# Start-up order of the tensor engine: array warm-up, later vector turn, and query-constant matmuls moved among the row transposes and folds

A Trainium2 kernel in raw Bass, reviewed for correctness before it was run.

## The reference

~~~python
import numpy as np
import jax
import jax.numpy as jnp
def _softmax(x, axis=-1):
    return jax.nn.softmax(x, axis=axis)
def _gelu(x):
    return jax.nn.gelu(x, approximate=True)
def _silu(x):
    return jax.nn.silu(x)
def _sigmoid(x):
    return jax.nn.sigmoid(x)
def _layernorm(x, axis=-1, eps=1e-05):
    m = jnp.mean(x, axis=axis, keepdims=True)
    v = jnp.var(x, axis=axis, keepdims=True)
    return (x - m) / jnp.sqrt(v + eps)
def _scatter_add(tgt, idx, src, axis=0):
    return tgt.at[idx].add(src)
def _segment_sum(src, seg, n):
    return jax.ops.segment_sum(src, seg, n)
kernel_name = 'mk_perceiver_d1_seqx_r2_9a9650'
def setup_inputs(seed: int=0):
    np.random.seed(seed)
    _w = jnp.asarray
    def _rec_inputs():
        import jax
        import jax.numpy as jnp
        _rk = jax.random.key(seed)
        x = -0.0003929 + 0.9999 * jax.random.normal(jax.random.fold_in(_rk, 1), (16, 64, 512), jnp.float32)
        _lenS = 64 - jax.random.randint(jax.random.fold_in(_rk, 7), (16,), 0, max(1, 64 // 4) + 1, jnp.int32)
        _lenS2 = 1601 - jax.random.randint(jax.random.fold_in(_rk, 8), (16,), 0, max(1, 1601 // 4) + 1, jnp.int32)
        _ctx_768P = jax.random.normal(jax.random.fold_in(_rk, 11), (16, 16, 384), jnp.float32)
        _ctx_768c = jax.random.dirichlet(jax.random.fold_in(_rk, 511), 0.3 * jnp.ones((16,), jnp.float32), (16, 1601))
        _ctx_768t = jnp.einsum('bsk,bkd->bsd', _ctx_768c, _ctx_768P)
        _ctx_768t = _ctx_768t * jax.lax.rsqrt(jnp.mean(jnp.square(_ctx_768t)) + 1e-12) * 0.953939
        ctx_768 = -7.36909e-05 + 0.999899 * (_ctx_768t + 0.3 * jax.random.normal(jax.random.fold_in(_rk, 611), (16, 1601, 384), jnp.float32))
        return (x, ctx_768)
    x, ctx_768 = _rec_inputs()
    def _L0_xattn_setup():
        import jax, jax.numpy as jnp
        import numpy as np
        EPS = 1e-05
        def layernorm(x, g, b):
            mu = jnp.mean(x, axis=-1, keepdims=True)
            var = jnp.mean(jnp.square(x - mu), axis=-1, keepdims=True)
            return (x - mu) * jax.lax.rsqrt(var + EPS) * g + b
        key = jax.random.key(seed)
        ks = jax.random.split(key, 12)
        B, L1, L2 = (8, 1024, 1024)
        D1, D2, E = (512, 384, 512)
        s1, s2, se = (D1 ** (-0.5), D2 ** (-0.5), E ** (-0.5))
        return {'modality1': jax.random.normal(ks[0], (B, L1, D1), jnp.float32), 'modality2': jax.random.normal(ks[1], (B, L2, D2), jnp.float32), 'ln1_g': jnp.ones((D1,), jnp.float32), 'ln1_b': jnp.zeros((D1,), jnp.float32), 'ln2_g': jnp.ones((D2,), jnp.float32), 'ln2_b': jnp.zeros((D2,), jnp.float32), 'Wq': jax.random.normal(ks[2], (D1, E), jnp.float32) * s1, 'bq': jax.random.normal(ks[3], (E,), jnp.float32) * 0.01, 'Wk': jax.random.normal(ks[4], (D2, E), jnp.float32) * s2, 'bk': jax.random.normal(ks[5], (E,), jnp.float32) * 0.01, 'Wv': jax.random.normal(ks[6], (D2, E), jnp.float32) * s2, 'bv': jax.random.normal(ks[7], (E,), jnp.float32) * 0.01, 'Wo': jax.random.normal(ks[8], (E, D1), jnp.float32) * se, 'bo': jax.random.normal(ks[9], (D1,), jnp.float32) * 0.01}
    _L0_xattn_all = _L0_xattn_setup()
    _L0_xattn_in = {k: v for k, v in _L0_xattn_all.items() if k in ('ln1_g', 'ln1_b', 'ln2_g', 'ln2_b', 'Wq', 'bq', 'Wk', 'bk', 'Wv', 'bv', 'Wo', 'bo')}
    del _L0_xattn_all
    def _L0_attn_setup():
        import jax, jax.numpy as jnp
        import numpy as np
        import math
        B, L, HID, H = (4, 512, 512, 16)
        DH = HID // H
        MAX_SEQ = 512
        key = jax.random.key(seed)
        ks = jax.random.split(key, 6)
        s = 0.02
        return {'x': jax.random.normal(ks[0], (B, L, HID), jnp.float32), 'Wq': jax.random.normal(ks[1], (HID, HID), jnp.float32) * s, 'bq': jnp.zeros((HID,), jnp.float32), 'Wk': jax.random.normal(ks[2], (HID, HID), jnp.float32) * s, 'bk': jnp.zeros((HID,), jnp.float32), 'Wv': jax.random.normal(ks[3], (HID, HID), jnp.float32) * s, 'bv': jnp.zeros((HID,), jnp.float32), 'Wo': jax.random.normal(ks[4], (HID, HID), jnp.float32) * s, 'bo': jnp.zeros((HID,), jnp.float32), 'rel_emb': jax.random.normal(ks[5], (2 * MAX_SEQ - 1, DH), jnp.float32) * s}
    _L0_attn_all = _L0_attn_setup()
    _L0_attn_in = {k: v for k, v in _L0_attn_all.items() if k in ('Wq', 'bq', 'Wk', 'bk', 'Wv', 'bv', 'Wo', 'bo', 'rel_emb')}
    del _L0_attn_all
    def _L0_ffn_setup():
        import jax, jax.numpy as jnp
        import numpy as np
        EMB = 512
        FF = 4 * EMB
        def _ternary(w):
            scale = jnp.maximum(jnp.mean(jnp.abs(w)), 1e-08)
            w_t = jnp.clip(jnp.round(w / scale), -1.0, 1.0)
            return w + jax.lax.stop_gradient(w_t - w)
        key = jax.random.key(seed)
        kx, k1, k2, kb1, kb2 = jax.random.split(key, 5)
        x = jax.random.normal(kx, (4, 1024, EMB), dtype=jnp.float32)
        lim1 = 1.0 / np.sqrt(EMB)
        lim2 = 1.0 / np.sqrt(FF)
        W1 = jax.random.uniform(k1, (FF, EMB), jnp.float32, -lim1, lim1)
        b1 = jax.random.uniform(kb1, (FF,), jnp.float32, -lim1, lim1)
        W2 = jax.random.uniform(k2, (EMB, FF), jnp.float32, -lim2, lim2)
        b2 = jax.random.uniform(kb2, (EMB,), jnp.float32, -lim2, lim2)
        return {'x': x, 'W1': W1, 'b1': b1, 'W2': W2, 'b2': b2}
    _L0_ffn_all = _L0_ffn_setup()
    _L0_ffn_in = {k: v for k, v in _L0_ffn_all.items() if k in ('W1', 'b1', 'W2', 'b2')}
    del _L0_ffn_all
    return {'x': x, 'ctx_768': ctx_768, 'L0_xattn_ln1_g': _L0_xattn_in['ln1_g'], 'L0_xattn_ln1_b': _L0_xattn_in['ln1_b'], 'L0_xattn_ln2_g': _L0_xattn_in['ln2_g'], 'L0_xattn_ln2_b': _L0_xattn_in['ln2_b'], 'L0_xattn_Wq': _L0_xattn_in['Wq'], 'L0_xattn_bq': _L0_xattn_in['bq'], 'L0_xattn_Wk': _L0_xattn_in['Wk'], 'L0_xattn_bk': _L0_xattn_in['bk'], 'L0_xattn_Wv': _L0_xattn_in['Wv'], 'L0_xattn_bv': _L0_xattn_in['bv'], 'L0_xattn_Wo': _L0_xattn_in['Wo'], 'L0_xattn_bo': _L0_xattn_in['bo'], 'L0_attn_Wq': _L0_attn_in['Wq'], 'L0_attn_bq': _L0_attn_in['bq'], 'L0_attn_Wk': _L0_attn_in['Wk'], 'L0_attn_bk': _L0_attn_in['bk'], 'L0_attn_Wv': _L0_attn_in['Wv'], 'L0_attn_bv': _L0_attn_in['bv'], 'L0_attn_Wo': _L0_attn_in['Wo'], 'L0_attn_bo': _L0_attn_in['bo'], 'L0_attn_rel_emb': _L0_attn_in['rel_emb'], 'L0_ffn_W1': _L0_ffn_in['W1'], 'L0_ffn_b1': _L0_ffn_in['b1'], 'L0_ffn_W2': _L0_ffn_in['W2'], 'L0_ffn_b2': _L0_ffn_in['b2']}
def reference(x, ctx_768, L0_xattn_ln1_g, L0_xattn_ln1_b, L0_xattn_ln2_g, L0_xattn_ln2_b, L0_xattn_Wq, L0_xattn_bq, L0_xattn_Wk, L0_xattn_bk, L0_xattn_Wv, L0_xattn_bv, L0_xattn_Wo, L0_xattn_bo, L0_attn_Wq, L0_attn_bq, L0_attn_Wk, L0_attn_bk, L0_attn_Wv, L0_attn_bv, L0_attn_Wo, L0_attn_bo, L0_attn_rel_emb, L0_ffn_W1, L0_ffn_b1, L0_ffn_W2, L0_ffn_b2):
    import jax
    import jax.numpy as jnp
    def _L0_xattn_ref(modality1, modality2, ln1_g, ln1_b, ln2_g, ln2_b, Wq, bq, Wk, bk, Wv, bv, Wo, bo):
        import jax, jax.numpy as jnp
        import numpy as np
        EPS = 1e-05
        def layernorm(x, g, b):
            mu = jnp.mean(x, axis=-1, keepdims=True)
            var = jnp.mean(jnp.square(x - mu), axis=-1, keepdims=True)
            return (x - mu) * jax.lax.rsqrt(var + EPS) * g + b
        E = Wq.shape[1]
        scaling = E ** (-0.5)
        x1 = layernorm(modality1, ln1_g, ln1_b)
        x2 = layernorm(modality2, ln2_g, ln2_b)
        q = x1 @ Wq + bq
        k = x2 @ Wk + bk
        v = x2 @ Wv + bv
        scores = jnp.einsum('bqe,bke->bqk', q, k) * scaling
        attn = jax.nn.softmax(scores, axis=-1)
        ctx = jnp.einsum('bqk,bke->bqe', attn, v)
        return ctx @ Wo + bo
    def _L0_attn_ref(x, Wq, bq, Wk, bk, Wv, bv, Wo, bo, rel_emb):
        import jax, jax.numpy as jnp
        import numpy as np
        import math
        B, L, HID, H = (4, 512, 512, 16)
        DH = HID // H
        MAX_SEQ = 512
        b, l, hid = x.shape
        dh = rel_emb.shape[1]
        h = hid // dh
        max_seq = (rel_emb.shape[0] + 1) // 2
        def heads(y):
            return y.reshape(b, l, h, dh).transpose(0, 2, 1, 3)
        q = heads(x @ Wq + bq)
        k = heads(x @ Wk + bk)
        v = heads(x @ Wv + bv)
        scores = jnp.einsum('bhid,bhjd->bhij', q, k) / math.sqrt(dh)
        scores = jnp.clip(scores, -100000.0, 100000.0)
        pos_idx = jnp.arange(l)[:, None] - jnp.arange(l)[None, :] + max_seq - 1
        rel_pos = rel_emb[pos_idx]
        scores = scores + jnp.einsum('bhid,ijd->bhij', q, rel_pos)
        attn = jax.nn.softmax(scores, axis=-1)
        attn = attn / (attn.sum(axis=-1, keepdims=True) + 1e-08)
        ctx = jnp.einsum('bhij,bhjd->bhid', attn, v)
        ctx = ctx.transpose(0, 2, 1, 3).reshape(b, l, hid)
        return ctx @ Wo + bo
    def _L0_ffn_ref(x, W1, b1, W2, b2):
        import jax, jax.numpy as jnp
        import numpy as np
        EMB = 512
        FF = 4 * EMB
        def _ternary(w):
            scale = jnp.maximum(jnp.mean(jnp.abs(w)), 1e-08)
            w_t = jnp.clip(jnp.round(w / scale), -1.0, 1.0)
            return w + jax.lax.stop_gradient(w_t - w)
        h = jnp.einsum('bsd,fd->bsf', x, _ternary(W1)) + b1
        h = jax.nn.gelu(h, approximate=False)
        out = jnp.einsum('bsf,df->bsd', h, _ternary(W2)) + b2
        return out
    x = x + _L0_xattn_ref(_layernorm(x, axis=-1), ctx_768, L0_xattn_ln1_g, L0_xattn_ln1_b, L0_xattn_ln2_g, L0_xattn_ln2_b, L0_xattn_Wq, L0_xattn_bq, L0_xattn_Wk, L0_xattn_bk, L0_xattn_Wv, L0_xattn_bv, L0_xattn_Wo, L0_xattn_bo)
    x = x + _L0_attn_ref(_layernorm(x, axis=-1), L0_attn_Wq, L0_attn_bq, L0_attn_Wk, L0_attn_bk, L0_attn_Wv, L0_attn_bv, L0_attn_Wo, L0_attn_bo, L0_attn_rel_emb)
    x = x + _L0_ffn_ref(_layernorm(x, axis=-1), L0_ffn_W1, L0_ffn_b1, L0_ffn_W2, L0_ffn_b2)
    return x
_drawn_inputs = setup_inputs
def setup_inputs(seed=0):
    import zlib
    import numpy as np
    out = dict(_drawn_inputs(seed))
    spreads = {'L0_xattn_ln1_g': (1.0, 0.2),
     'L0_xattn_ln1_b': (0.0, 0.621),
     'L0_xattn_ln2_g': (1.0, 0.2),
     'L0_xattn_ln2_b': (0.0, 0.1),
     'L0_attn_bq': (0.0, 0.8),
     'L0_attn_bk': (0.0, 2.0),
     'L0_attn_bv': (0.0, 0.1),
     'L0_attn_bo': (0.0, 0.1)}
    factors = {'L0_xattn_bq': 37.261,
     'L0_xattn_bk': 64.0,
     'L0_xattn_bv': 7.594,
     'L0_xattn_bo': 7.241,
     'L0_attn_Wq': 8.0,
     'L0_attn_Wk': 8.0,
     'L0_attn_rel_emb': 8.0,
     'L0_ffn_b1': 50.597,
     'L0_ffn_b2': 64.0}
    for name, (base, spread) in spreads.items():
        noise = np.random.default_rng([zlib.crc32(name.encode()), seed]).standard_normal(out[name].shape)
        drawn = base * np.exp(spread * noise) if base else spread * noise
        out[name] = jnp.asarray(drawn.astype(out[name].dtype))
    for name, factor in factors.items():
        out[name] = (out[name] * factor).astype(out[name].dtype)
    return out
~~~

## The kernel before

This version passed the check below.

Parts that the change does not touch are left out, as marked.

~~~python
from contextlib import ExitStack
import concourse.bass as bass
from concourse import mybir
F32 = mybir.dt.float32
F16 = mybir.dt.float16
BF16 = mybir.dt.bfloat16
ALU = mybir.AluOpType
ACT = mybir.ActivationFunctionType
AX = mybir.AxisListType
P = 128
def build_program(nc, A, out):
    B, L, D = A["x"].shape
    _, S, DC = A["ctx_768"].shape
    E = A["L0_xattn_Wq"].shape[1]
    ROWS = B * L
    NT = ROWS // P
    KD, KC, KE = D // P, DC // P, E // P
    FT = S // P
    TAIL = S - FT * P
    NJ = FT + 1
    NP = B // 2
    CH = 4
    NCH = (NJ + CH - 1) // CH
    NL = (NJ + 1) // 2
    LEAD = 5
    NK = FT * P + TAIL
    SCALE = float(E) ** -0.5
    EPS = 1e-5
    ctx = ExitStack()
    with ctx:
        def sb(name, shape, dt=F32):
            return ctx.enter_context(nc.sbuf_tensor(name, shape, dt))
        def sem(name):
            return ctx.enter_context(nc.semaphore(name))
        bank = [ctx.enter_context(nc.psum_tensor(f"bank{i}", [P, 512], F32)) for i in range(2)]
        s_ps = ctx.enter_context(nc.psum_tensor("s_ps", [P, 2048], F32))
        scores_ps = [s_ps[:, 0:1024], s_ps[:, 1024:2048]]
        u_ps = ctx.enter_context(nc.psum_tensor("u_ps", [P, 512], F32))
        max_ps = ctx.enter_context(nc.psum_tensor("max_ps", [P, 512], F32))
        ones_f = sb("ones_f", [P, P])
        ident_f = sb("ident_f", [P, P])
        ident_h = sb("ident_h", [P, P], F16)
        minus_half = sb("minus_half", [P, 16])
        x_sb = sb("x_sb", [P, NT, D])
        VEC = {}
        rows = 0
        for key, n in (("xattn_ln1_g", KD), ("xattn_ln1_b", KD), ("xattn_bq", KE), ("xattn_bk", KE),
                       ("xattn_ln2_g", KC), ("xattn_ln2_b", KC), ("xattn_bv", KE), ("attn_bq", KD),
                       ("attn_bk", KD), ("ffn_b1", A["L0_ffn_b1"].shape[0] // P)):
            VEC[key] = (rows, n)
            rows += n
        NVEC = rows
        vec = sb("vec", [P, NVEC])
        vec_s = sb("vec_s", [P, NVEC])
        def cols(key, c):
            return vec_s[:, VEC[key][0] + c:VEC[key][0] + c + 1]
        def col(key, c):
            return vec[:, VEC[key][0] + c:VEC[key][0] + c + 1]
        yT_all = sb("yT_all", [P, KD, ROWS])
        cT = yT_all[:, 0:KC, :]
        t_vec = sb("t_vec", [P, KE])
        u_const = sb("u_const", [P, KC])
        c_const = sb("c_const", [P, 1])
        cq = sb("cq", [P, NT])
        sv_vec = sb("sv_vec", [P, KE])
        AREA = 174 * 1024 - 64
        area = sb("area", [P, AREA // 4])
        def carve(at, shape, dt=F32):
# ... lines 69 to 74 left out
            v = v if dt == F32 else v.bitcast(dt)
            if len(shape) > 2:
                letters = "abcde"[:len(shape) - 1]
                v = v.rearrange(f"p ({' '.join(letters)}) -> p {' '.join(letters)}", **{l: n for l, n in zip(letters[1:], shape[2:])})
            return v, at + (size + 3) // 4 * 4
# ... lines 80 to 82 left out
        wqT, at = carve(at, [P, KE, D])
        wkT, at = carve(at, [P, KE, DC + 1])
        wqk, at = carve(at, [P, KD, DC + 1])
        xwo, _ = carve(0, [P, KE, D])
        xwv, _ = carve(KD * E * 4, [P, KC, E])
        wvT, _ = carve((KD + KC) * E * 4, [P, KE, DC])
        DENSE_KEPT = at
        vec_rows, _ = carve(at, [NVEC, P])
        xwvo, at = carve(at, [P, KC, D])
        ln_st, ln_at = carve(at, [P, NT, 6])
# ... lines 93 to 97 left out
        F = A["L0_ffn_b1"].shape[0]
        KF = F // P
        H = D // A["L0_attn_rel_emb"].shape[1]
        DH = D // H
        HC = P // DH
        HP = H // 2
        REL = 2 * L
        MAXP = (A["L0_attn_rel_emb"].shape[0] + 1) // 2
# ... lines 106 to 112 left out
        DENSE_BIG = at
        WPIECE = 4 * F // 4
# ... lines 115 to 120 left out
        a_sb, at = carve(at, [P, KC, ROWS])
        raw = pair([P, 2, NJ, DC])
        y, _ = carve(at - 2 * NJ * DC * 4, [P, NT, D])
        xT = pair([P, 2, KC, CH * P])
        yw, _ = carve(at - 2 * KC * CH * P * 4, [P, D])
        pb, at = carve(at, [P, NK])
        NS = 2 * NJ
# ... lines 128 to 140 left out
        NSLOT = ROWS // P
# ... lines 142 to 145 left out
        awo, at = carve(at, [P, KD, D])
        cnat, at = carve(at, [P, DC])
        assert at <= DENSE_KEPT
        at = DENSE_BIG
# ... lines 150 to 184 left out
        WSUM, WSCALE, WTHR, WNTHR, BMAX, FS, FINV, BEXP = 56, 28, 30, 32, 39, 40, 41, 42
        ksc = sm(48, KD)
        skew = nc.dram_tensor("skew", (P, H * REL), F32, kind="Internal").ap()
        ws, wr, ww = bank[0], bank[1], max_ps
        hbank = [s_ps[:, 512 * i:512 * (i + 1)] for i in range(HC)]
        gbank = [scores_ps[1][:, 0:512], scores_ps[1][:, 512:1024]]
        names = []
        names += ("consts_ready ident_ready padding_set vec_loaded vec_turned vec_ready wq_loaded "
                    "wk_loaded xvo_loaded").split()
        names += ("ln_stat ln_aggr ln_var ln_rstd ln_done xT_ready yT_out").split()
        names += ("query_weights_ps query_weights_out crow_ps cq_products cq_sums cq_ready folded_ps a_ready xvo_ps "
                    "xvo_taken").split()
        names += ("key_stats_done key_moments_done negmu_ready var_ready rstd_ready key_normed key_normed_v key_turned "
# ... lines 198 to 216 left out
        ctx_in = A["ctx_768"]
        tb = [s_ps[:, 512 * i:512 * (i + 1)] for i in range(4)]
        xb3 = [bank[0], bank[1], max_ps]
        OUT_S = 3 * KE
        OUT_T = OUT_S + KE
        OUT_C = OUT_T + KD + 2
        XVO_TURNED, XVO_ROW = KE, KE + KC + 1
        WO_OUT = KE
        EXTRA = {j: ("fold", j) for j in range(KC)}
        EXTRA |= {KC + i: ("xvo", i) for i in range(XVO_ROW + 1)}
        PT_USES = [(k, q, g) for k in range(NP + 2) for q, g in ((k - 1, 0), (k - 2, NCH), (k - 1, 1), (k - 1, 2), (k - 1, 3))
                   if 0 <= q < NP]
        PT_COUNT = {(q, g): i for i, (k, q, g) in enumerate(PT_USES)}
        FBANK = [wr, ww, wr, ww]
        TURN_AT = [{"k": [0], "relative": [1, 2], "values": [3]},
                   {"scores": [4], "xattn_o": [5], "y_turn": [6], "q": [7], "k": [8], "relative": [9], "att_turn": [10, 11],
                    "values": [12], "att_values": [13], "att_o": [14, 15]}]
        W_BUF = [0, 1, 2, 3, 0, 1, 0, 1]
        W_BEFORE = {4: 0, 5: 1, 6: 4, 7: 5}
        NW = 8
# ... lines 237 to 245 left out
        POOL_NORMS = 2 * (NJ - NCH + 1)
# ... lines 247 to 265 left out
        def _(sp):
            sp.dma_start(wk[:, :, :], A["L0_xattn_Wk"].rearrange("(c p) e -> p c e", p=P)).then_inc(s["wk_loaded"], 16)
            sp.dma_start(wq[:, :, :], A["L0_xattn_Wq"].rearrange("(c p) e -> p c e", p=P)).then_inc(s["wq_loaded"], 16)
            for key, (r, n) in VEC.items():
                sp.dma_start(vec_rows[r:r + n, :], A["L0_" + key].rearrange("(c p) -> c p", p=P)).then_inc(s["vec_loaded"], 16)
            for t in range(NT):
                sp.dma_start(x_sb[:, t, :], A["x"].rearrange("b l d -> (b l) d")[t * P:(t + 1) * P, :]).then_inc(x_loaded[t // (NT // 2)], 16)
# ... lines 273 to 283 left out
            for k in range(NL):
                load_pair(0, k)
            sp.wait_ge(s["query_weights_ps"], 2 * KE + KD + 4)
            sp.dma_start(xwv, A["L0_xattn_Wv"].rearrange("(c p) e -> p c e", p=P)).then_inc(s["xvo_loaded"], 16)
            sp.dma_start(xwo, A["L0_xattn_Wo"].rearrange("(c p) e -> p c e", p=P)).then_inc(s["xvo_loaded"], 16)
# ... lines 289 to 312 left out
            for dst, key in ((awq, "attn_Wq"), (awk, "attn_Wk"), (awv, "attn_Wv"), (awo, "attn_Wo")):
                sp.dma_start(dst, A["L0_" + key].rearrange("(c p) e -> p c e", p=P)).then_inc(s["dense_loaded"], 16)
            sp.wait_ge(s["pt_taken"], len(PT_USES))
            def load_w(i):
                if i in W_BEFORE:
# ... lines 318 to 353 left out
        def _(pool):
            pool.memset(ones_f[:, :], 1.0).then_inc(s["consts_ready"], 1)
            pool.memset(minus_half[:, :], -0.5).then_inc(s["consts_ready"], 1)
            pool.wait_ge(s["consts_ready"], 2)
            pool.affine_select(out=ident_f[:, :], in_=ones_f[:, :], compare_op=ALU.is_equal, fill=0.0, base=0,
                               pattern=[[-1, P]], channel_multiplier=1).then_inc(s["ident_ready"], 1)
            for i in range(4):
# ... lines 361 to 372 left out
                pool.tensor_scalar(raw[b][0:m, u, j, :], raw[b][0:m, u, j, :], negmu[b][0:m, i:i + 1], rs[b][0:m, i:i + 1],
                                   ALU.add, ALU.mult).then_inc(s["key_normed"], 1)
            for p in range(NP):
                for g in range(NCH):
                    rstd(p, g)
                    for j in range(CH * g, min(CH * (g + 1), NJ)):
                        if j % CH < CH - 1:
                            for u in range(2):
                                norm(p, j, u)
            def pw(a, b, t, var, done):
                pool.wait_ge(s[var], t + 1)
                pool.tensor_tensor(sm(b), sm(a), minus_half[:, 0:1], ALU.pow).then_inc(s[done], 1)
            pool.wait_ge(s["pt_taken"], len(PT_USES))
            pool.affine_select(out=anti_f[:, :], in_=ones_f[:, :], compare_op=ALU.is_equal, fill=0.0, base=-(P - 1),
                               pattern=[[1, P]], channel_multiplier=1).then_inc(s["anti_ready"], 1)
            pool.wait_ge(s["anti_ready"], 1)
            pool.wait_ge(s["rows_loaded"], 16 * (HC + 3))
            pool.tensor_tensor(xbo, xbo, xvo_bias, ALU.add).then_inc(s["x_biased"], 1)
            pool.wait_ge(s["x_biased"], 1)
            def with_bias(ts):
                for t in ts:
                    pool.tensor_tensor(x_sb[:, t, :], x_sb[:, t, :], xbo, ALU.add).then_inc(s["x_biased"], 1)
            with_bias([0])
            def dense(t, proj, att, ffn):
                if proj:
                    pw(VE1, RS1, t, "ln1_var", "ln1_rstd")
                if isinstance(t, int) and t == 0:
                    with_bias(range(1, NT))
                if att:
                    pw(VE2, RS2, t - 1, "ln2_var", "ln2_rstd")
                    pool.wait_ge(s["att_out_taken"], t)
                    at_least(pool, s["out_ready"], t - 1)
                    pool.tensor_tensor(xb2, zc, fb2, ALU.add).then_inc(s["residual2_ready"], 1)
            run_dense(pool, dense)
        @block.scalar
        def _(act):
            act.wait_ge(s["ident_ready"], 1)
            act.copy(ident_h[:, :], ident_f[:, :]).then_inc(s["ident_ready"], 1)
            act.wait_ge(s["vec_ready"], 2)
            for e in range(KE):
                act.wait_ge(s["query_weights_ps"], e + 1)
                act.copy(wkT[:, e, 0:DC], tb[e][:, 0:DC]).then_inc(s["query_weights_out"], 1)
            for e in range(KE):
                act.wait_ge(s["query_weights_ps"], KE + e + 1)
                act.copy(wqT[:, e, :], tb[e]).then_inc(s["query_weights_out"], 1)
            act.wait_ge(s["query_weights_ps"], 2 * KE + 2)
            for e in range(KE):
                act.activation(wkT[:, e, DC:DC + 1], u_ps[:, e:e + 1], ACT.Identity, bias=col("xattn_bk", e), scale=1.0).then_inc(s["query_weights_out"], 1)
            act.wait_ge(s["query_weights_ps"], 2 * KE + 2)
            for e in range(KE):
                act.activation(t_vec[:, e:e + 1], u_ps[:, KE + e:KE + e + 1], ACT.Identity, bias=col("xattn_bq", e), scale=1.0).then_inc(s["query_weights_out"], 1)
            for c in range(KD):
                act.wait_ge(s["query_weights_ps"], 2 * KE + 3 + c)
                act.activation(wqk[:, c, :], tb[c][:, 0:DC + 1], ACT.Identity, bias=0.0, scale=col("xattn_ln1_g", c)).then_inc(s["query_weights_out"], 1)
            act.wait_ge(s["query_weights_ps"], 2 * KE + KD + 4)
            act.copy(u_const[:, :], u_ps[:, 8:8 + KC]).then_inc(s["query_weights_out"], 1)
            act.copy(c_const[:, :], u_ps[:, 16:17]).then_inc(s["query_weights_out"], 1)
            def rows_out(h):
                for t in range(NT // 2 * h, NT // 2 * (h + 1)):
                    act.wait_ge(s["xT_ready"], t + 1)
                    act.copy(yT_all[:, :, t * P:(t + 1) * P], xb3[t % 3][:, :].rearrange("p (c r) -> p c r", c=KD)).then_inc(s["yT_out"], 1)
            def xvo_out(i, src):
                act.wait_ge(s["xvo_ps"], i + 1)
                if i == 0:
                    for e in range(KE):
                        act.activation(sv_vec[:, e:e + 1], src[:, e:e + 1], ACT.Identity, bias=col("xattn_bv", e), scale=1.0).then_inc(s["xvo_taken"], 1)
                elif i <= XVO_TURNED:
                    act.copy(wvT[:, i - 1, :], src[:, 0:DC]).then_inc(s["xvo_taken"], 1)
                elif i < XVO_ROW:
                    m = i - XVO_TURNED - 1
                    act.activation(xwvo[:, m, :], src[:, :], ACT.Identity, bias=0.0, scale=col("xattn_ln2_g", m)).then_inc(s["xvo_taken"], 1)
                else:
                    act.copy(xvo_bias, src[:, :]).then_inc(s["xvo_taken"], 1)
            rows_out(0)
            rows_out(1)
            def magnitude(i, half):
                if half == 0:
                    act.wait_ge(wsum_loaded[i % 4], 16 * (i // 4 + 1))
                part = wsum_raw[:, i % 4, half * WPIECE // 2:(half + 1) * WPIECE // 2]
                act.activation(part, part, ACT.Abs, bias=0.0, scale=1.0, accum_out=sm(WSUM + 2 * i + half)).then_inc(s["wsum_done"], 1)
            def evacuate(p, j):
                c, m = NCH * p + j // CH, P if j < FT else TAIL
                if c == 1:
                    act.wait_ge(s["cq_sums"], NT)
# ... lines 457 to 466 left out
            def pt_out(q, g):
# ... lines 468 to 472 left out
                m = P if n == CH else TAIL
                act.copy(pT[0:m, o:o + n, :], max_ps[0:m, 0:n * P].rearrange("p (s k) -> p s k", k=P)).then_inc(s["pt_taken"], 1)
            def context_out(r):
                act.wait_ge(s["pt_turned"], PT_COUNT[r, NCH] + 1)
                act.copy(cT[:, :, r * P:(r + 1) * P], max_ps[:, 0:KC * P].rearrange("p (c q) -> p c q", c=KC)).then_inc(s["pt_taken"], 1)
            for p in range(NP + 2):
                q, r = p - 1, p - 2
                for j in range(NJ):
                    if p < NP:
                        evacuate(p, j)
                        if p == 0 and j in EXTRA and EXTRA[j][0] == "xvo":
                            xvo_out(EXTRA[j][1], (u_ps, max_ps)[j % 2])
                        if 2 <= p < 6 and j in (3, 5, 8, 11):
                            n = (3, 5, 8, 11).index(j)
# ... lines 487 to 533 left out
            def turned_out(t, place):
                if not isinstance(t, int) or t > 1:
                    return
                for g in TURN_AT[t].get(place, []):
                    act.wait_ge(s["turned_w_ps"], g + 1)
                    i, half = g // 2, g % 2
                    src = u_ps[:, :].bitcast(F16)
                    if i < NW // 2:
                        act.copy(w1T[:, 2 * half:2 * half + 2, 4 * i * P:4 * (i + 1) * P], src.rearrange("p (o f) -> p o f", o=2)).then_inc(s["turned_w_taken"], 1)
                    else:
                        act.copy(w2T[:, 8 * half:8 * half + 8, (i - 4) * P:(i - 3) * P], src.rearrange("p (f o) -> p f o", f=8)).then_inc(s["turned_w_taken"], 1)
            def dense(t, proj, att, ffn):
                turned_out(t, "scores")
                turned_out(t, "xattn_o")
                if ffn:
                    z_out(t - 2)
                    gelus(t - 2, range(3))
                if proj:
                    yT_out(t)
                turned_out(t, "y_turn")
                if ffn:
                    gelus(t - 2, [3])
                if att:
                    row_exp(t - 1)
                if proj:
                    q_out(t)
                    turned_out(t, "q")
                    k_out(t)
                    turned_out(t, "k")
                    g_out(t)
                turned_out(t, "relative")
                if att:
                    pt_out(t - 1)
                for place in ("att_turn", "values", "att_values", "att_o"):
                    turned_out(t, place)
            run_dense(act, dense)
        @block.tensor
        def _(pe):
            pe.wait_ge(s["ident_ready"], 2)
            pe.wait_ge(s["vec_loaded"], 16 * len(VEC))
            pe.transpose(max_ps[:, 0:NVEC], vec_rows[:, :], ident_f[0:NVEC, 0:NVEC]).then_inc(s["vec_turned"], 1)
            pe.wait_ge(s["wk_loaded"], 16)
            for e in range(KE):
                for c in range(KC):
                    ins = pe.transpose(tb[e][:, c * P:(c + 1) * P], wk[:, c, e * P:(e + 1) * P], ident_f[:, :])
                ins.then_inc(s["query_weights_ps"], 1)
            pe.wait_ge(s["wq_loaded"], 16)
            for e in range(KE):
                pe.wait_ge(s["query_weights_out"], e + 1)
                for c in range(KD):
                    ins = pe.transpose(tb[e][:, c * P:(c + 1) * P], wq[:, c, e * P:(e + 1) * P], ident_f[:, :])
                ins.then_inc(s["query_weights_ps"], 1)
            pe.wait_ge(s["vec_ready"], 2)
            for n, (w, vec_key, kk) in enumerate(((wk, "xattn_ln2_b", KC), (wq, "xattn_ln1_b", KD))):
                for e in range(KE):
                    for c in range(kk):
                        ins = pe.matmul(u_ps[:, KE * n + e:KE * n + e + 1], w[:, c, e * P:(e + 1) * P], col(vec_key, c),
                                        start=(c == 0), stop=(c == kk - 1))
                ins.then_inc(s["query_weights_ps"], 1)
            pe.wait_ge(s["query_weights_out"], OUT_S)
            for c in range(KD):
                for e in range(KE):
                    ins = pe.matmul(tb[c][:, 0:DC + 1], wqT[:, e, c * P:(c + 1) * P], wkT[:, e, :], start=(e == 0), stop=(e == KE - 1))
                ins.then_inc(s["query_weights_ps"], 1)
            pe.wait_ge(s["query_weights_out"], OUT_T)
            for m in range(KC):
                for e in range(KE):
                    ins = pe.matmul(u_ps[:, 8 + m:9 + m], wkT[:, e, m * P:(m + 1) * P], t_vec[:, e:e + 1], start=(e == 0), stop=(e == KE - 1))
            ins.then_inc(s["query_weights_ps"], 1)
            for e in range(KE):
                ins = pe.matmul(u_ps[:, 16:17], t_vec[:, e:e + 1].to_broadcast([P, P]), wkT[:, e, DC:DC + 1], start=(e == 0), stop=(e == KE - 1))
            ins.then_inc(s["query_weights_ps"], 1)
            def turn_rows(h):
                for t in range(NT // 2 * h, NT // 2 * (h + 1)):
                    pe.wait_ge(s["ln_done"], NT + t + 1)
                    at_least(pe, s["yT_out"], t - 2)
                    for c in range(KD):
                        ins = pe.transpose(xb3[t % 3][:, c * P:(c + 1) * P], y[:, t, c * P:(c + 1) * P], ident_f[:, :])
                    ins.then_inc(s["xT_ready"], 1)
            def const_row():
                pe.wait_ge(s["query_weights_out"], OUT_T + KD)
                for c in range(KD):
                    ins = pe.matmul(tb[3][:, c * P:(c + 1) * P], wqk[:, c, DC:DC + 1].to_broadcast([P, P]), ident_f[:, :], start=True, stop=True)
                ins.then_inc(s["crow_ps"], 1)
            def fold(h, m, dst):
                if m == 0:
                    pe.wait_ge(s["yT_out"], NT // 2 * (h + 1))
                    pe.wait_ge(s["query_weights_out"], OUT_C)
                for c in range(KD):
                    ins = pe.matmul(dst[:, :], wqk[:, c, m * P:(m + 1) * P], yT_all[:, c, h * 512:(h + 1) * 512], start=(c == 0), stop=(c == KD - 1))
                ins.then_inc(s["folded_ps"], 1)
            def xvo(i, dst):
                if i == 0:
                    pe.wait_ge(s["xvo_loaded"], 32)
                    for e in range(KE):
                        for c in range(KC):
                            ins = pe.matmul(dst[:, e:e + 1], xwv[:, c, e * P:(e + 1) * P], col("xattn_ln2_b", c), start=(c == 0), stop=(c == KC - 1))
                elif i <= XVO_TURNED:
                    for c in range(KC):
                        ins = pe.transpose(dst[:, c * P:(c + 1) * P], xwv[:, c, (i - 1) * P:i * P], ident_f[:, :])
                elif i < XVO_ROW:
                    m = i - XVO_TURNED - 1
                    pe.wait_ge(s["xvo_taken"], WO_OUT + XVO_TURNED)
                    for e in range(KE):
                        ins = pe.matmul(dst[:, :], wvT[:, e, m * P:(m + 1) * P], xwo[:, e, :], start=(e == 0), stop=(e == KE - 1))
                else:
                    for e in range(KE):
                        ins = pe.matmul(dst[:, :], sv_vec[:, e:e + 1].to_broadcast([P, P]), xwo[:, e, :], start=(e == 0), stop=(e == KE - 1))
                ins.then_inc(s["xvo_ps"], 1)
            def extra(j):
                kind, i = EXTRA[j]
                dst = (u_ps, max_ps)[j % 2]
                if kind == "fold":
                    if i >= 2:
                        pe.wait_ge(s["a_ready"], KC + i - 1)
                    fold(1, i, dst)
                else:
                    if i < 2:
                        pe.wait_ge(s["a_ready"], KC + i + 2)
                    else:
                        pe.wait_ge(s["xvo_taken"], WO_OUT + i - 2)
                    xvo(i, dst)
            const_row()
            turn_rows(0)
            for m in range(KC):
                fold(0, m, tb[m])
            turn_rows(1)
            def turn(p, j):
                b, m = p % 2, P if j < FT else TAIL
                if j % CH < CH - 1:
                    pe.wait_ge(s["key_normed"], POOL_NORMS * p + 2 * (j - j // CH) + 2)
                else:
                    pe.wait_ge(s["key_normed_v"], 2 * (NCH - 1) * p + 2 * (j // CH) + 2)
                if p == 0 and j == 0:
                    pe.wait_ge(s["yT_out"], NT)
                for u in range(2):
                    at_least(pe, s["turned_copied"], 2 * (NJ * p + j) + u - 1)
                    for c in range(KC):
                        ins = pe.transpose(bank[u][:, c * P:c * P + m], raw[b][0:m, u, j, c * P:(c + 1) * P], ident_f[0:m, 0:m])
                    ins.then_inc(s["key_turned"], 1)
            def scores(p, ch):
                x = xT[(NCH * p + ch) % 2]
                n = min(CH, NJ - CH * ch) * P if ch < NCH - 1 else TAIL
                if ch == 0 and p in (0, NP // 2):
                    pe.wait_ge(s["a_ready"], KC * (1 + p // (NP // 2)))
                if p == 0 and ch == NCH - 1:
                    pe.wait_ge(s["cq_sums"], NT)
                at_least(pe, s["exp_done"], 2 * p - 1 if ch == 0 else 2 * p)
                pe.wait_ge(s["turned_copied"], 2 * (NJ * p + min(CH * (ch + 1), NJ)))
                for c in range(KC):
                    for u in range(2):
                        ins = pe.matmul(s_ps[u * L:(u + 1) * L, ch * CH * P:ch * CH * P + n], a_sb[:, c, (2 * p + u) * L:(2 * p + u + 1) * L],
                                        x[:, u, c, 0:n], start=(c == 0), stop=(c == KC - 1))
                ins.then_inc(s["chunk_scored"], 1)
            def turn_probs(q, g):
                n = min(CH, NJ - CH * g)
                m = P if n == CH else TAIL
                at_least(pe, s["pt_taken"], PT_COUNT[q, g])
                if q == 0 and g == 0:
                    pe.wait_ge(s["xvo_taken"], WO_OUT + XVO_ROW)
                pe.wait_ge(s["exp_done"], 2 * q + (1 if g == 0 else 2))
                for i in range(n):
                    ins = pe.transpose(max_ps[0:m, i * P:(i + 1) * P], pb[:, (CH * g + i) * P:(CH * g + i) * P + m], ident_f[:, :])
                ins.then_inc(s["pt_turned"], 1)
            def weighted(q, j):
                b, m = q % 2, P if j < FT else TAIL
# ... lines 700 to 703 left out
                for u in range(2):
                    ins = pe.matmul(u_ps[u * L:(u + 1) * L, 0:DC], pT[0:m, j % NSLOT, u * L:(u + 1) * L], raw[b][0:m, u, j, :],
                                    start=(j == 0), stop=(j == NJ - 1))
                ins.then_inc(s["tile_weighted"], 1)
            def turn_context(r):
                pe.wait_ge(s["pt_taken"], PT_COUNT[r, NCH])
                pe.wait_ge(s["context_scaled"], r + 1)
                for c in range(KC):
                    ins = pe.transpose(max_ps[:, c * P:(c + 1) * P], cnat[:, c * P:(c + 1) * P], ident_f[:, :])
                ins.then_inc(s["pt_turned"], 1)
            for p in range(NP + 2):
                q, r = p - 1, p - 2
                for j in range(NJ):
# ... lines 717 to 739 left out
                    if p < NP and j == NJ - 1:
                        scores(p, 2)
                        scores(p, 3)
            pe.wait_ge(s["pt_taken"], len(PT_USES))
            pe.wait_ge(s["dense_loaded"], 16 * 4)
            def small_sums():
# ... lines 746 to 750 left out
                pe.wait_ge(s["b1_step"], 1)
                pe.transpose(gbank[0][0:1, 0:P], sm(BMAX), ident_f[:, :]).then_inc(s["small_ps"], 1)
                pe.wait_ge(s["b1_step"], 2)
                pe.matmul(gbank[1][:, 0:2], ones_f[0:1, :], small[0:1, 44:46], start=True, stop=True).then_inc(s["small_ps"], 1)
            def turn_w(t, place):
                if not isinstance(t, int) or t > 1:
                    return
                for g in TURN_AT[t].get(place, []):
# ... lines 759 to 761 left out
                    for b in range(8):
                        at = (b % 4) * D + (2 * half + b // 4) * P if i < NW // 2 else (8 * half + b) * P
                        ins = pe.transpose(u_ps[:, b * P // 2:(b + 1) * P // 2].bitcast(F16), wter[i % 3][:, at:at + P], ident_h[:, :])
                    ins.then_inc(s["turned_w_ps"], 1)
            def xattn_o(t):
# ... lines 767 to 794 left out
            def att_turn(t):
                pe.wait_ge(s["probs_ready"], t + 1)
                for i in range(2):
                    for q in range(4):
                        hp = 4 * i + q
                        ins = pe.transpose(gbank[i][:, q * P:(q + 1) * P], psb[:, 2 * hp:2 * hp + 2, :].rearrange("p a b -> p (a b)"), ident_f[:, :])
                    ins.then_inc(s["probs_turned"], 1)
            def y_turn(t):
                pe.wait_ge(s["y_ready"], t + 1)
                for c in range(KD):
                    ins = pe.transpose(ws[:, c * P:(c + 1) * P], yn[:, c * P:(c + 1) * P], ident_f[:, :])
                ins.then_inc(s["y_turned"], 1)
            def ffn_out(t, quarters):
# ... lines 808 to 811 left out
                for f in range(KF // 4 * quarters[0], KF // 4 * (quarters[-1] + 1)):
                    for g in (gh, gl):
                        ins = pe.matmul(u_ps[:, :], g[:, f, :], w2T[:, f, :], start=(f == 0 and g is gh), stop=(f == KF - 1 and g is gl))
                if quarters[-1] == 3:
                    ins.then_inc(s["ffn_out_ps"], 1)
# ... lines 817 to 858 left out
            def z_turn(t):
                pe.wait_ge(s["z_ready"], t + 1)
                for c in range(KD):
                    ins = pe.transpose(ww[:, c * P:(c + 1) * P], zn[:, c * P:(c + 1) * P], ident_f[:, :])
                ins.then_inc(s["z_turned"], 1)
            def dense(t, proj, att, ffn):
# ... lines 865 to 919 left out
        def _(dve):
            def stats(w):
# ... lines 922 to 933 left out
                if j % CH == CH - 1 or j == NJ - 1:
# ... lines 935 to 938 left out
                    dve.tensor_scalar(negmu[b][:, sl], mv[b][:, sl, 0], -1.0, None, ALU.mult).then_inc(s["negmu_ready"], 1)
            dve.wait_ge(s["vec_turned"], 1)
            dve.tensor_copy(vec[:, :], max_ps[:, 0:NVEC]).then_inc(s["vec_ready"], 1)
            dve.tensor_scalar(vec_s[:, :], max_ps[:, 0:NVEC], SCALE, None, ALU.mult).then_inc(s["vec_ready"], 1)
            for u in range(2):
                dve.memset(mv[u][:, :, :], 1.0).then_inc(s["padding_set"], 1)
# ... lines 945 to 974 left out
            def weights(h, c, src):
                dve.wait_ge(s["folded_ps"], KC * h + c + 1)
                dve.tensor_scalar(a_sb[:, c, h * 512:(h + 1) * 512], src[:, :], u_const[:, c:c + 1], cols("xattn_ln2_g", c), ALU.add,
                                  ALU.mult).then_inc(s["a_ready"], 1)
            def query_constants():
                dve.wait_ge(s["crow_ps"], 1)
                dve.wait_ge(s["ln_done"], 2 * NT)
                for t in range(NT):
                    at_least(dve, s["cq_sums"], t)
                    dve.tensor_tensor_reduce(yw, y[:, t, :], tb[3][:, :], 1.0, 0.0, ALU.mult, ALU.add, cq[:, t:t + 1]).then_inc(s["cq_sums"], 1)
                dve.wait_ge(s["cq_sums"], NT)
                dve.wait_ge(s["query_weights_out"], OUT_C)
                dve.tensor_scalar(cq[:, :], cq[:, :], c_const[:, :], SCALE, ALU.add, ALU.mult).then_inc(s["cq_ready"], 1)
            query_constants()
            for c in range(KC):
                weights(0, c, tb[c])
            def own_norm(p, j):
                b = p % 2
# ... lines 993 to 1015 left out
            def context(r):
                dve.wait_ge(s["tile_weighted"], NJ * (r + 1))
                dve.wait_ge(s["reciprocal_ready"], r + 1)
                at_least(dve, s["pt_turned"], PT_COUNT[r - 1, NCH] + 1 if r >= 1 else 0)
                dve.tensor_scalar(cnat, u_ps[:, 0:DC], rz[:, r % 2:r % 2 + 1], None, ALU.mult).then_inc(s["context_scaled"], 1)
            for p in range(NP + 2):
                q, r = p - 1, p - 2
                for j in range(NJ):
# ... lines 1024 to 1028 left out
                    if w + LEAD < NJ * NP:
                        stats(w + LEAD)
                    if p == 0 and j in EXTRA and EXTRA[j][0] == "fold":
                        weights(1, EXTRA[j][1], (u_ps, max_ps)[j % 2])
                    if 0 <= r and j == 2:
                        context(r)
# ... lines 1035 to 1045 left out
            def small_values():
# ... lines 1047 to 1049 left out
                dve.wait_ge(s["b1_max_step"], 2)
                dve.tensor_scalar(ksc[:, :], vec[:, VEC["attn_bk"][0]:VEC["attn_bk"][0] + KD], DH ** -0.5, None, ALU.mult).then_inc(s["b1_step"], 1)
                for w in range(2):
                    link(dve.tensor_reduce(sm(WSCALE + w), ww[:, NW * w:NW * (w + 1)], AX.X, ALU.add))
# ... lines 1054 to 1058 left out
                INT = mybir.dt.int32
# ... lines 1060 to 1064 left out
            def ternary(i):
# ... lines 1066 to 1071 left out
                dve.scalar_tensor_tensor(out=wter[i % 3], in0=wraw[W_BUF[i]], scalar=sm(WTHR + i // 4), in1=wneg, op0=ALU.is_gt,
                                         op1=ALU.subtract).then_inc(s["ternary_done"], 1)
            dve.wait_ge(s["pt_taken"], len(PT_USES))
            dve.tensor_reduce(sm(BMAX), vec[:, VEC["ffn_b1"][0]:VEC["ffn_b1"][0] + KF], AX.X, ALU.max, apply_absolute_value=True).then_inc(s["b1_step"], 1)
            def context_tile(t):
                at_least(dve, s["xattn_ps"], t)
# ... lines 1078 to 1088 left out
            def softmax_a(t):
# ... lines 1090 to 1097 left out
                dve.wait_ge(s["rowmax_done"], t + 1)
                dve.tensor_tensor(ssb, ssb, rows16[:, 0, :].unsqueeze(2).to_broadcast([P, H, L]), ALU.subtract).then_inc(s["rowsub_done"], 1)
            def softmax_b(t):
                dve.wait_ge(s["rowexp_done"], t + 1)
# ... lines 1102 to 1110 left out
                lk(dve.tensor_tensor(rows16[:, 4, :], rows16[:, 4, :], rows16[:, 2, :], ALU.mult), 5)
                dve.tensor_tensor(psb, psb, rows16[:, 4, :].unsqueeze(2).to_broadcast([P, H, L]), ALU.mult).then_inc(s["probs_ready"], 1)
            def x1(t):
                dve.wait_ge(s["x_biased"], t + 2)
# ... lines 1115 to 1139 left out
            def v_out(t):
                dve.wait_ge(s["v_ps"], t + 1)
                dve.tensor_tensor(v2, wr[:, :].rearrange("p (v x) -> p v x", v=2), abv[:, 0:D // 2].unsqueeze(1).to_broadcast([P, 2, D // 2]),
                                  ALU.add).then_inc(s["v_taken"], 1)
            def z_low(t):
                dve.wait_ge(s["z_high_ready"], t + 1)
                dve.tensor_tensor(zl.rearrange("p a b -> p (a b)"), ww[:, :], zh.rearrange("p a b -> p (a b)"), ALU.subtract).then_inc(s["z_low_ready"], 1)
            def result(t):
                dve.wait_ge(s["ffn_out_ps"], t + 1)
                dve.wait_ge(s["residual2_ready"], t + 1)
                at_least(dve, s["stored"], 16 * t)
                dve.scalar_tensor_tensor(out=ot, in0=u_ps[:, :], scalar=sm(FINV), in1=xb2, op0=ALU.mult, op1=ALU.add).then_inc(s["out_ready"], 1)
            def dense(t, proj, att, ffn):
                first = t if isinstance(t, int) and t < 2 else None
# ... lines 1154 to 1191 left out
def kernel(**inputs):
# ... lines 1193 to 1198 left out
    for name, a in inputs.items():
        a = _np.ascontiguousarray(a)
        arrays[f"in_{name}_dram"] = a
        args[name] = nc.dram_tensor(f"in_{name}_dram", a.shape, _mybir.dt.from_np(a.dtype), kind="ExternalInput").ap()
    out = nc.dram_tensor("out_dram", inputs["x"].shape, _mybir.dt.float32, kind="ExternalOutput").ap()
# ... lines 1204 to 1206 left out
~~~

## The change

The change shortens the start-up of the fused kernel on the tensor engine. It issues 20 throwaway transposes so the array is busy while the first weights load. It delays the turn of the small vectors until after the Wk and Wq transposes, and moves the ScalarE wait on those vectors to their first use. The row transposes now start before the small query-constant matmuls, and the second half of the rows is turned between the folds, so that TensorE has work while other engines drain PSUM.

~~~diff
--- before.py
+++ after.py
@@ -23,8 +23,9 @@
     NCH = (NJ + CH - 1) // CH
     NL = (NJ + 1) // 2
     LEAD = 5
     NK = FT * P + TAIL
+    WARM = 20
     SCALE = float(E) ** -0.5
     EPS = 1e-5
     ctx = ExitStack()
     with ctx:
@@ -407,15 +408,15 @@
         @block.scalar
         def _(act):
             act.wait_ge(s["ident_ready"], 1)
             act.copy(ident_h[:, :], ident_f[:, :]).then_inc(s["ident_ready"], 1)
-            act.wait_ge(s["vec_ready"], 2)
             for e in range(KE):
                 act.wait_ge(s["query_weights_ps"], e + 1)
                 act.copy(wkT[:, e, 0:DC], tb[e][:, 0:DC]).then_inc(s["query_weights_out"], 1)
             for e in range(KE):
                 act.wait_ge(s["query_weights_ps"], KE + e + 1)
                 act.copy(wqT[:, e, :], tb[e]).then_inc(s["query_weights_out"], 1)
+            act.wait_ge(s["vec_ready"], 2)
             act.wait_ge(s["query_weights_ps"], 2 * KE + 2)
             for e in range(KE):
                 act.activation(wkT[:, e, DC:DC + 1], u_ps[:, e:e + 1], ACT.Identity, bias=col("xattn_bk", e), scale=1.0).then_inc(s["query_weights_out"], 1)
             act.wait_ge(s["query_weights_ps"], 2 * KE + 2)
@@ -569,10 +570,10 @@
             run_dense(act, dense)
         @block.tensor
         def _(pe):
             pe.wait_ge(s["ident_ready"], 2)
-            pe.wait_ge(s["vec_loaded"], 16 * len(VEC))
-            pe.transpose(max_ps[:, 0:NVEC], vec_rows[:, :], ident_f[0:NVEC, 0:NVEC]).then_inc(s["vec_turned"], 1)
+            for i in range(WARM):
+                pe.transpose(u_ps[:, i % 4 * P:(i % 4 + 1) * P], ident_f[:, :], ident_f[:, :])
             pe.wait_ge(s["wk_loaded"], 16)
             for e in range(KE):
                 for c in range(KC):
                     ins = pe.transpose(tb[e][:, c * P:(c + 1) * P], wk[:, c, e * P:(e + 1) * P], ident_f[:, :])
@@ -582,8 +583,10 @@
                 pe.wait_ge(s["query_weights_out"], e + 1)
                 for c in range(KD):
                     ins = pe.transpose(tb[e][:, c * P:(c + 1) * P], wq[:, c, e * P:(e + 1) * P], ident_f[:, :])
                 ins.then_inc(s["query_weights_ps"], 1)
+            pe.wait_ge(s["vec_loaded"], 16 * len(VEC))
+            pe.transpose(max_ps[:, 0:NVEC], vec_rows[:, :], ident_f[0:NVEC, 0:NVEC]).then_inc(s["vec_turned"], 1)
             pe.wait_ge(s["vec_ready"], 2)
             for n, (w, vec_key, kk) in enumerate(((wk, "xattn_ln2_b", KC), (wq, "xattn_ln1_b", KD))):
                 for e in range(KE):
                     for c in range(kk):
@@ -594,23 +597,24 @@
             for c in range(KD):
                 for e in range(KE):
                     ins = pe.matmul(tb[c][:, 0:DC + 1], wqT[:, e, c * P:(c + 1) * P], wkT[:, e, :], start=(e == 0), stop=(e == KE - 1))
                 ins.then_inc(s["query_weights_ps"], 1)
-            pe.wait_ge(s["query_weights_out"], OUT_T)
-            for m in range(KC):
-                for e in range(KE):
-                    ins = pe.matmul(u_ps[:, 8 + m:9 + m], wkT[:, e, m * P:(m + 1) * P], t_vec[:, e:e + 1], start=(e == 0), stop=(e == KE - 1))
-            ins.then_inc(s["query_weights_ps"], 1)
-            for e in range(KE):
-                ins = pe.matmul(u_ps[:, 16:17], t_vec[:, e:e + 1].to_broadcast([P, P]), wkT[:, e, DC:DC + 1], start=(e == 0), stop=(e == KE - 1))
-            ins.then_inc(s["query_weights_ps"], 1)
             def turn_rows(h):
                 for t in range(NT // 2 * h, NT // 2 * (h + 1)):
                     pe.wait_ge(s["ln_done"], NT + t + 1)
                     at_least(pe, s["yT_out"], t - 2)
                     for c in range(KD):
                         ins = pe.transpose(xb3[t % 3][:, c * P:(c + 1) * P], y[:, t, c * P:(c + 1) * P], ident_f[:, :])
                     ins.then_inc(s["xT_ready"], 1)
+            def query_constants():
+                pe.wait_ge(s["query_weights_out"], OUT_T)
+                for m in range(KC):
+                    for e in range(KE):
+                        ins = pe.matmul(u_ps[:, 8 + m:9 + m], wkT[:, e, m * P:(m + 1) * P], t_vec[:, e:e + 1], start=(e == 0), stop=(e == KE - 1))
+                ins.then_inc(s["query_weights_ps"], 1)
+                for e in range(KE):
+                    ins = pe.matmul(u_ps[:, 16:17], t_vec[:, e:e + 1].to_broadcast([P, P]), wkT[:, e, DC:DC + 1], start=(e == 0), stop=(e == KE - 1))
+                ins.then_inc(s["query_weights_ps"], 1)
             def const_row():
                 pe.wait_ge(s["query_weights_out"], OUT_T + KD)
                 for c in range(KD):
                     ins = pe.matmul(tb[3][:, c * P:(c + 1) * P], wqk[:, c, DC:DC + 1].to_broadcast([P, P]), ident_f[:, :], start=True, stop=True)
@@ -652,13 +656,15 @@
                         pe.wait_ge(s["a_ready"], KC + i + 2)
                     else:
                         pe.wait_ge(s["xvo_taken"], WO_OUT + i - 2)
                     xvo(i, dst)
+            turn_rows(0)
+            query_constants()
             const_row()
-            turn_rows(0)
-            for m in range(KC):
-                fold(0, m, tb[m])
+            fold(0, 0, tb[0])
+            fold(0, 1, tb[1])
             turn_rows(1)
+            fold(0, 2, tb[2])
             def turn(p, j):
                 b, m = p % 2, P if j < FT else TAIL
                 if j % CH < CH - 1:
                     pe.wait_ge(s["key_normed"], POOL_NORMS * p + 2 * (j - j // CH) + 2)
~~~

## The check

The check is the build for the chip, then a run in the instruction-level simulator with its race detector on. The run must end, and the outputs must be finite and agree with the reference within bounds. The ways it can end:

A. it passes
B. a data race: two accesses to the same memory (SBUF, PSUM or DRAM) that nothing orders, a PSUM bank conflict among them
C. a semaphore race: a wait that different increments can meet, or an increment or clear that is not ordered with a wait and can change what the wait sees
D. deadlock or hang: instructions wait on each other for ever, whether the build finds the cycle, the simulator stops, or the run times out
E. NaN or inf turns up in an output or on the way
F. wrong values: finite, but they differ from the reference by more than the check allows
G. a read of memory that was never written or still holds another tile's data, or an access out of bounds
H. the build refuses the kernel: no space, an operand or instruction that the hardware rules do not allow, or a check of the builder such as low-precision accumulation
I. the chip stops the program with an error

## The review, before the run

Sizes: NT=8, KD=4, KC=3, KE=4. So OUT_S=12, OUT_T=16, OUT_C=22. The row transposes rotate over three banks, `xb3 = [bank[0], bank[1], max_ps]`.

**Reordered TensorE stream against the ScalarE stream (highest risk).** Increments of `query_weights_ps` in the new order:
- Wk transposes give 4, for a total of 4.
- Wq transposes give 4, for a total of 8.
- The two `u_ps` matmul groups give 2, for a total of 10.
- The wqk products give KD=4, for a total of 14.
- `turn_rows(0)` comes next and gives none.
- `query_constants()` then gives 2, for a total of 16.

ScalarE runs its stream in the old order. After the wqk copies, which wait for 11 to 14, it executes `act.wait_ge(s["query_weights_ps"], 2 * KE + KD + 4)`, a wait for 16. Only after that and the `u_const` and `c_const` copies does it reach `rows_out(0)`. That function holds the only `yT_out` increments this phase can get.

`turn_rows(0)` on TensorE, trip by trip:
- t=0, 1, 2 use bank[0], bank[1] and max_ps. `at_least(pe, s["yT_out"], t - 2)` asks for -2, -1 and 0, so nothing blocks once `ln_done` arrives.
- t=3 returns to bank[0] and asks for `yT_out` >= 1.

At that point `yT_out` is 0, because ScalarE is stopped at the wait for 16 while the semaphore stands at 14. The missing two increments are in `query_constants()`, behind t=3 in TensorE's own program order. TensorE waits for ScalarE and ScalarE waits for TensorE. No other engine increments either semaphore in the code shown, and the diff moves nothing else on ScalarE.

Before the change the constants were issued ahead of `turn_rows(0)`, so the count reached 16 first. The rest starves too: VectorE's `query_constants` waits for `crow_ps`, which `const_row()` never issues.

**Vector turn moved later.** TensorE's Wq transposes wait for `query_weights_out` 1 to 4. ScalarE's copies no longer sit behind `vec_ready`, so this does not make a cycle. The wait now stands before the first `col(...)` read on ScalarE, and TensorE still waits for `vec_ready` 2 before its own. VectorE starts later, behind `vec_turned`, but still proceeds.

**vec_rows.** It shares bytes with `xwvo`, which is first written much later by `xvo_out`. Safe.

**max_ps.** VectorE's two reads finish before `vec_ready` reaches 2. TensorE waits for that before t=2 overwrites the bank. Safe.

**Warm-up in u_ps.** Columns `i % 4 * P` end at 512, one bank. Its input `ident_f` is ready by `ident_ready` 2. Nobody reads the result, and later matmuls there use `start=(c == 0)`. Matmuls complete in program order, so the repeated writes stay ordered. Safe.

**u_ps columns 8 to 16.** TensorE waits for OUT_T=16, by which time ScalarE has finished reading columns 0 to 7. Safe.

**tb banks.** `const_row` waits for 20, after tb[3] was copied out. `fold(0, 0, tb[0])` waits for `yT_out` 4 and `query_weights_out` 22. The third fold now follows `turn_rows(1)`; its target tb[2] has been drained and VectorE reads it only at `folded_ps` 3. Safe if reached.

**turn_rows(1).** It asks for `yT_out` 2 to 5, and `rows_out(0)` and `rows_out(1)` run back to back, so this half would advance.

**Numerics and shapes.** The operands are unchanged; only order moves.

Least trust: the `yT_out` wait of `turn_rows(0)` at t=3 against ScalarE's wait for 16. Moving only `turn_rows(0)` could have worked with ScalarE's constant copies placed after `rows_out(0)`, or with no more than three tiles turned before the constants.

Chances: A 2%, B 1%, C 1%, D 94%, E 0.5%, F 0.5%, G 0.5%, H 0.5%, I 0%.

Forecast: D.

## The result

The version deadlocked.

~~~text
DeadlockException: Deadlock detected!
simulate(): machine quiescent with 53 timeline(s) still parked — deadlock:
  core 0 I-2041: parked on DeviceAcquire { device: Engine { engine: PE, component: WAIT_STAGE }, role: OTHER, parts: DeviceParts { mask: 65535, mode: 0 } }
  core 0 I-2041: parked on SemWait { wait: SyncWait { sync_type: semaphore, id: 115, ant_name: Some("yT_out"), wait_mode: sem_ge_imm, wait_value: Some(1), wait_reg: None }, receive_overhead_ns: 29 }
  core 0 I-2042: parked on DeviceAcquire { device: Engine { engine: PE, component: WAIT_STAGE }, role: OTHER, parts: DeviceParts { mask: 65535, mode: 0 } }
  core 0 I-2043: parked on DeviceAcquire { device: Engine { engine: PE, component: WAIT_STAGE }, role: OTHER, parts: DeviceParts { mask: 65535, mode: 0 } }
  core 0 I-2044: parked on DeviceAcquire { device: Engine { engine: PE, component: WAIT_STAGE }, role: OTHER, parts: DeviceParts { mask: 65535, mode: 0 } }
  core 0 I-2046: parked on DeviceAcquire { device: Engine { engine: PE, component: WAIT_STAGE }, role: OTHER, parts: DeviceParts { mask: 65535, mode: 0 } }
  core 0 I-2047: parked on DeviceAcquire { device: Engine { engine: PE, component: WAIT_STAGE }, role: OTHER, parts: DeviceParts { mask: 65535, mode: 0 } }
  core 0 I-2048: parked on DeviceAcquire { device: Engine { engine: PE, component: WAIT_STAGE }, role: OTHER, parts: DeviceParts { mask: 65535, mode: 0 } }
  core 0 I-2049: parked on DeviceAcquire { device: Engine { engine: PE, component: WAIT_STAGE }, role: OTHER, parts: DeviceParts { mask: 65535, mode: 0 } }
  core 0 I-2052: parked on DeviceAcquire { device: Engine { engine: PE, component: ISSUE_QUEUE }, role: OTHER, parts: DeviceParts { mask: 65535, mode: 0 } }
  core 0 I-370: parked on SemWait { wait: SyncWait { sync_type: semaphore, id: 129, ant_name: Some("var_ready"), wait_mode: sem_ge_imm, wait_value: Some(2), wait_reg: None }, receive_overhead_ns: 35 }
  core 0 I-372: parked on DeviceAcquire { device: Engine { engine: Pool, component: WAIT_STAGE }, role: OTHER, parts: DeviceParts { mask: 65535, mode: 0 } }
  core 0 I-6841: parked on SemWait { wait: SyncWait { sync_type: semaphore, id: 118, ant_name: Some("crow_ps"), wait_mode: sem_ge_imm, wait_value: Some(1), wait_reg: None }, receive_overhead_ns: 11 }
  core 0 I-756: parked on SemWait { wait: SyncWait { sync_type: semaphore, id: 116, ant_name: Some("query_weights_ps"), wait_mode: sem_ge_imm, wait_value: Some(16), wait_reg: None }, receive_overhead_ns: 8 }
  core 0 I-757: parked on DeviceAcquire { device:
~~~

## The repair

A later version passed the same check. Against the failing version:

~~~diff
--- before.py
+++ after.py
@@ -419,38 +419,38 @@
             act.wait_ge(s["query_weights_ps"], 2 * KE + 2)
             for e in range(KE):
                 act.activation(wkT[:, e, DC:DC + 1], u_ps[:, e:e + 1], ACT.Identity, bias=col("xattn_bk", e), scale=1.0).then_inc(s["query_weights_out"], 1)
             act.wait_ge(s["query_weights_ps"], 2 * KE + 2)
             for e in range(KE):
                 act.activation(t_vec[:, e:e + 1], u_ps[:, KE + e:KE + e + 1], ACT.Identity, bias=col("xattn_bq", e), scale=1.0).then_inc(s["query_weights_out"], 1)
             for c in range(KD):
                 act.wait_ge(s["query_weights_ps"], 2 * KE + 3 + c)
                 act.activation(wqk[:, c, :], tb[c][:, 0:DC + 1], ACT.Identity, bias=0.0, scale=col("xattn_ln1_g", c)).then_inc(s["query_weights_out"], 1)
-            act.wait_ge(s["query_weights_ps"], 2 * KE + KD + 4)
-            act.copy(u_const[:, :], u_ps[:, 8:8 + KC]).then_inc(s["query_weights_out"], 1)
-            act.copy(c_const[:, :], u_ps[:, 16:17]).then_inc(s["query_weights_out"], 1)
             def rows_out(h):
                 for t in range(NT // 2 * h, NT // 2 * (h + 1)):
                     act.wait_ge(s["xT_ready"], t + 1)
                     act.copy(yT_all[:, :, t * P:(t + 1) * P], xb3[t % 3][:, :].rearrange("p (c r) -> p c r", c=KD)).then_inc(s["yT_out"], 1)
             def xvo_out(i, src):
                 act.wait_ge(s["xvo_ps"], i + 1)
                 if i == 0:
                     for e in range(KE):
                         act.activation(sv_vec[:, e:e + 1], src[:, e:e + 1], ACT.Identity, bias=col("xattn_bv", e), scale=1.0).then_inc(s["xvo_taken"], 1)
                 elif i <= XVO_TURNED:
                     act.copy(wvT[:, i - 1, :], src[:, 0:DC]).then_inc(s["xvo_taken"], 1)
                 elif i < XVO_ROW:
                     m = i - XVO_TURNED - 1
                     act.activation(xwvo[:, m, :], src[:, :], ACT.Identity, bias=0.0, scale=col("xattn_ln2_g", m)).then_inc(s["xvo_taken"], 1)
                 else:
                     act.copy(xvo_bias, src[:, :]).then_inc(s["xvo_taken"], 1)
             rows_out(0)
+            act.wait_ge(s["query_weights_ps"], 2 * KE + KD + 4)
+            act.copy(u_const[:, :], u_ps[:, 8:8 + KC]).then_inc(s["query_weights_out"], 1)
+            act.copy(c_const[:, :], u_ps[:, 16:17]).then_inc(s["query_weights_out"], 1)
             rows_out(1)
             def magnitude(i, half):
                 if half == 0:
                     act.wait_ge(wsum_loaded[i % 4], 16 * (i // 4 + 1))
                 part = wsum_raw[:, i % 4, half * WPIECE // 2:(half + 1) * WPIECE // 2]
                 act.activation(part, part, ACT.Abs, bias=0.0, scale=1.0, accum_out=sm(WSUM + 2 * i + half)).then_inc(s["wsum_done"], 1)
             def evacuate(p, j):
                 c, m = NCH * p + j // CH, P if j < FT else TAIL
                 if c == 1:
~~~

## Which parts matter

Each of these was run through the same check:

- only the part of the repair at lines 428 to 430 (from `act.wait_ge(s["query_weights_ps"], 2 * KE + KD + 4)`) of the failing version: deadlocked, as before
- only the part of the repair at lines 448 to 448 (from `rows_out(1)`) of the failing version: deadlocked, as before

## Why

The fault is a two-way wait between TensorE and ScalarE. The change created it by moving `turn_rows(0)` ahead of the constant matmuls on TensorE while ScalarE kept its old order.

TensorE's new order is: the wqk products, then `turn_rows(0)`, then `query_constants()`, then `const_row()`. ScalarE's order is: the wqk copies, then `act.wait_ge(s["query_weights_ps"], 2 * KE + KD + 4)`, then the two constant copies, then `rows_out(0)`.

With KE=4 and KD=4 the increments of `query_weights_ps` are:
- Wk transposes: 4.
- Wq transposes: 4.
- Two `u_ps` groups: 2.
- wqk products: 4.

The semaphore stands at 14 when TensorE enters `turn_rows(0)`. ScalarE's wait is for 8 + 4 + 4 = 16. The last two increments are in `query_constants()`, which comes after `turn_rows(0)` in TensorE's code.

In `turn_rows(0)`, `at_least(pe, s["yT_out"], t - 2)` asks for -2, -1 and 0 in trips 0 to 2. Trip 3 comes round to the first of the three banks of `xb3` and asks for 1. In the lines shown only `rows_out` increments `yT_out`, and it follows the wait for 16 in ScalarE's code. So trip 3 of `turn_rows(0)` waits for `rows_out(0)`, which waits behind the constant copies, which wait for `query_constants()`, which stands behind trip 3.

The tool's message shows both ends of this cycle. I-2041 is parked on `yT_out` with `wait_value: Some(1)`. Of the `yT_out` waits shown, only trip 3 asks for 1. I-756 is parked on `query_weights_ps` with `wait_value: Some(16)`. The wait on `crow_ps` follows from these: `const_row()` is never issued, and VectorE's `query_constants` waits for it. The `var_ready` wait is probably downstream as well, but the lines that increment it are left out.

The repair moves the wait for 16 and the two constant copies to the place between `rows_out(0)` and `rows_out(1)`. Past the wqk copies, ScalarE then waits only on `xT_ready` before it increments `yT_out`, so trip 3 proceeds, `query_constants()` runs and the count reaches 16. This is a cure, because both streams now handle the first half of the rows before the constants. No wait was loosened.

Both halves of the move are needed, and the runs of parts agree:
- Inserting the block before `rows_out(1)` while leaving the old one in place keeps the wait for 16 ahead of `rows_out(0)`, so the same cycle remains.
- Deleting the old block alone opens this cycle but leaves `query_weights_out` at 20 by the lines shown. `fold(0, 0, tb[0])` waits for OUT_C, which is 22, and VectorE waits for it too. That run also deadlocked; its message is not printed, so the place is inferred from the counts.

The warm-up transposes, the later turn of the vectors, the moved `vec_ready` wait and the third fold after `turn_rows(1)` have no part in the fault. The repair leaves them all unchanged and that version passes.

## On a chip

A chip would be expected to hang as well, since both waits are ordinary semaphore waits that no instruction ahead of them can satisfy. The Trainium skill's page "Debugging Trainium Hangs" lists an unsatisfiable set of semaphore waits as a cause of kernel hangs, and the cycle itself rests on the code. No run on a chip is shown.

## The review in hindsight

The review was right, and the tool's two parked values, 1 on `yT_out` and 16 on `query_weights_ps`, are the ones it worked out. The deciding step was adding up `query_weights_ps` in the new TensorE order, finding "14" at the entry of `turn_rows(0)`, and setting it against the unmoved ScalarE wait for 16.

The second step was walking the trips of the three-bank rotation until `t - 2` became positive at t=3. Looking only at the first three trips would have shown no blocking.

It also predicted that VectorE would starve on `crow_ps`, which the message shows. The first remedy it named, ScalarE's constant copies placed after `rows_out(0)`, is the repair that passed. Its other remedy, at most three tiles turned before the constants, was not run.

The places it called safe (the warm-up in `u_ps`, the later vector turn, the reordered folds) remain in the passing version. No real flaw shows.

## What to carry to other kernels

When work is reordered on one engine's stream, lay the partner engine's stream beside it and check that it produces and drains in a compatible order; here a producer order changed and the drain order did not. Add up each counting semaphore in the new order and compare it with every wait that was not moved. Walk a rotating-buffer loop past its depth, because here, with three banks, the first trip that waits for the draining engine is the fourth. When moving a wait together with its increments, count both the old and the new place, since here either half of the move alone still deadlocked.
